# A change to a kernel

A Trainium2 kernel in Tile for eight cores. Each change is traced through the code before it is run; then its result is given, and at the end why.

## The inputs

From the reference program:

~~~python
kernel_name = 'mk_adj_resnorm_d2_adj_r2_e395fe'
~~~

The reference program's inputs, by name, type and shape, before any split over the cores:

~~~text
x: bfloat16 [4096, 128]
adj: bfloat16 [4096, 4096]
L0_gnn_W1: bfloat16 [128, 128]
L0_gnn_f1: bfloat16 [4096]
L0_gnn_W2: bfloat16 [128, 128]
L0_gnn_f2: bfloat16 [4096]
L1_gnn_W1: bfloat16 [128, 128]
L1_gnn_W2: bfloat16 [128, 128]
L1_gnn_Wf: bfloat16 [128, 128]
~~~

## The kernel

This version passes the check below.

~~~python
import concourse.bass as bass
import concourse.tile as tile
from concourse import mybir
from concourse.masks import make_identity
BF = mybir.dt.bfloat16
F32 = mybir.dt.float32
AF = mybir.ActivationFunctionType
ALU = mybir.AluOpType
ET = mybir.EngineType
GROUPS = [list(range(8))]
R = 8
T = 4
P = 128
BANK = 2048
def input_shard_spec():
    sh = ("core_a", "core_b", "hbm")
    return {
        "adj": (sh, None),
        "L0_gnn_f1": (sh,),
        "L0_gnn_f2": (sh,),
    }
def kernel(tc, ins, outs):
    nc = tc.nc
    out = outs[0]
    adj = ins["adj"]
    x = ins["x"]
    with (
        tc.sbuf_pool(name="sb", bufs=1) as sb,
        tc.psum_pool(name="pacc", bufs=1) as pacc,
        tc.psum_pool(name="psm", bufs=2) as psm,
        tc.psum_pool(name="flex", bufs=1) as flex,
    ):
        pid = nc.sync.partition_id()
        ident = sb.tile([P, P], BF, name="ident")
        make_identity(nc, ident[:])
        an = [sb.tile([P, R * 512], BF, name=f"an{t}") for t in range(T)]
        adj_v = adj[:, :].rearrange("(q t) j -> q t j", t=T)
        xs = sb.tile([P, R, T, P], BF, name="xs")
        xv = x[:, :].rearrange("(r p t) d -> p r t d", r=R, t=T)
        nc.sync.dma_start(out=an[0][:, 0:1024], in_=adj_v[:, 0, 0:1024])
        nc.scalar.dma_start(out=xs[:, 0:4], in_=xv[:, 0:4])
        nc.sync.dma_start(out=an[0][:, 1024:4096], in_=adj_v[:, 0, 1024:4096])
        nc.scalar.dma_start(out=xs[:, 4:8], in_=xv[:, 4:8])
        W = {}
        def load_w(n):
            W[n] = sb.tile([P, P], BF, name=n)
            nc.scalar.dma_start(out=W[n][:], in_=ins[n][:, :])
        f = {}
        def load_f(n):
            f[n] = sb.tile([P, T], BF, name=n)
            nc.scalar.dma_start(out=f[n][:], in_=ins[n][:].rearrange("(p t) -> p t", t=T))
        load_w("L0_gnn_W1")
        load_f("L0_gnn_f1")
        for t in range(1, T):
            for h in range(2):
                nc.sync.dma_start(
                    out=an[t][:, 2048 * h : 2048 * (h + 1)], in_=adj_v[:, t, 2048 * h : 2048 * (h + 1)])
        load_w("L0_gnn_W2")
        load_f("L0_gnn_f2")
        load_w("L1_gnn_W1")
        load_w("L1_gnn_W2")
        load_w("L1_gnn_Wf")
        xo = sb.tile([P, T, P], BF, name="xo")
        nc.sync.dma_start(out=xo[:], in_=x[bass.ds(pid * 512, 512), :].rearrange("(p t) d -> p t d", t=T))
        epst = sb.tile([P, 1], F32, name="epst")
        nc.vector.memset(epst[:], 1e-5)
        AT = sb.tile([P, T, R * T, P], BF, name="AT")
        S = [[sb.tile([P, R, P], BF, name=f"S{k}_{t}") for t in range(T)] for k in range(3)]
        XG = [sb.tile([P, R, 2 * P], BF, name=f"XG{t}") for t in range(T)]
        OG = [sb.tile([P, R, w * P], BF, name=f"OG{k}") for k, w in enumerate((2, 1, 1))]
        shared = [s[:] for k in S for s in k] + [s[:] for s in XG] + [s[:] for s in OG]
        def acc_tile(c, shape, name):
            if c < 2:
                return pacc.tile(shape, F32, tag=f"a{c}", name=name)
            return flex.tile(shape, F32, name=name, offset=BANK * c)
        with (
            tc.collective(replica_groups=GROUPS, shared_outs=shared, sems=len(shared)) as cc,
            tc.manual_schedule(engines={ET.PE}),
        ):
            nsem = [0]
            def gather(dst, src):
                k = nsem[0]
                nsem[0] += 1
                inc = cc.remote_dma_broadcast_einops(dst[:], src, remote_sem=cc.sems[k], repeat="R p f -> S p R f")
                cc.wait_inc(cc.sems[k], inc, acquire=[dst[:]])
            acc1 = {}
            npt = [0]
            def trans(t, g):
                i = npt[0]
                npt[0] += 1
                pt = flex.tile([P, 8, P], BF, name=f"pt{i}", offset=BANK * (i % 4))
                for k in range(8):
                    r, tt = 2 * g + k // 4, k % 4
                    nc.tensor.transpose(pt[:, k, :], an[t][:, 512 * r + tt : 512 * (r + 1) : T], ident[:])
                dst = AT[:, t, 8 * g : 8 * g + 8, :]
                if i % 2 == 0:
                    nc.vector.tensor_copy(dst, pt[:])
                else:
                    nc.scalar.copy(dst, pt[:])
            def m1(t, g):
                if g == 0:
                    acc1[t] = pacc.tile([P, P], F32, tag=f"a{t % 2}", name=f"acc1_{t}")
                for k in range(8):
                    kt = 8 * g + k
                    nc.tensor.matmul(acc1[t][:], lhsT=xs[:, kt // 4, kt % 4, :], rhs=AT[:, t, kt, :],
                                     start=(kt == 0), stop=(kt == 31))
            def fin_w(a, w, name, fb=None, t=0, relu=False):
                b = sb.tile([P, P], BF, name=name + "b")
                if relu:
                    nc.scalar.activation(b[:], a[:], AF.Relu)
                else:
                    nc.scalar.copy(b[:], a[:])
                ps = psm.tile([P, P], F32, tag="small", name=name + "p")
                nc.tensor.matmul(ps[:], lhsT=b[:], rhs=w, start=True, stop=True)
                s = sb.tile([P, P], BF, name=name + "s")
                if fb is not None:
                    nc.vector.tensor_tensor(out=s[:], in0=ps[:], in1=fb[:, t : t + 1].to_broadcast([P, P]), op=ALU.mult)
                else:
                    nc.vector.tensor_copy(s[:], ps[:])
                return s
            def fin1(t):
                s = fin_w(acc1[t], W["L0_gnn_W1"][:], f"f1_{t}", fb=f["L0_gnn_f1"], t=t)
                gather(S[0][t], s[:])
            seq = [(t, g) for t in range(T) for g in range(4)]
            LAG = 2
            pend = []
            for n, (t, g) in enumerate(seq):
                trans(t, g)
                if n >= LAG:
                    m1(*seq[n - LAG])
                    if pend:
                        fin1(pend.pop())
                    if seq[n - LAG][1] == 3:
                        pend.append(seq[n - LAG][0])
            for n in range(len(seq) - LAG, len(seq)):
                m1(*seq[n])
            fin1(3)
            G = sb.tile([P, P], BF, name="G")
            pg = psm.tile([P, P], F32, tag="small", name="pg")
            nc.tensor.matmul(pg[:], lhsT=W["L1_gnn_W1"][:], rhs=W["L1_gnn_W2"][:], start=True, stop=True)
            nc.vector.tensor_copy(G[:], pg[:])
            WfT = sb.tile([P, P], BF, name="WfT")
            pw = psm.tile([P, P], BF, tag="small", name="pw")
            nc.tensor.transpose(pw[:], W["L1_gnn_Wf"][:], ident[:])
            nc.vector.tensor_copy(WfT[:], pw[:])
            def blk(a, src, k, c, natural, start, stop):
                for r in range(R):
                    kt = 4 * r + k
                    st = start and r == 0
                    sp = stop and r == R - 1
                    if natural:
                        nc.tensor.matmul(a[:], lhsT=AT[:, c, kt, :], rhs=src[k][:, r, :], start=st, stop=sp)
                    else:
                        nc.tensor.matmul(a[:], lhsT=src[k][:, r, :], rhs=AT[:, c, kt, :], start=st, stop=sp)
            def bigpass(src, n, natural, fin):
                a = {c: acc_tile(c, [P, P], f"acc{n}_{c}") for c in range(2)}
                for k, c in [(0, 0), (1, 0), (0, 1), (1, 1), (2, 0), (2, 1), (3, 0)]:
                    blk(a[c], src, k, c, natural, k == 0, k == 3)
                blk(a[1], src, 3, 1, natural, False, True)
                fin(a[0], 0)
                a[2] = acc_tile(2, [P, P], f"acc{n}_2")
                blk(a[2], src, 0, 2, natural, True, False)
                fin(a[1], 1)
                for k in range(1, 4):
                    blk(a[2], src, k, 2, natural, False, k == 3)
                a[3] = acc_tile(3, [P, P], f"acc{n}_3")
                blk(a[3], src, 0, 3, natural, True, False)
                fin(a[2], 2)
                for k in range(1, 4):
                    blk(a[3], src, k, 3, natural, False, k == 3)
                fin(a[3], 3)
            def fin2(a, t):
                s = fin_w(a, W["L0_gnn_W2"][:], f"f2_{t}", relu=True)
                gather(S[1][t], s[:])
            def fin3(a, t):
                s = sb.tile([P, P], BF, name=f"f3_{t}s")
                nc.vector.tensor_tensor(
                    out=s[:], in0=a[:], in1=f["L0_gnn_f2"][:, t : t + 1].to_broadcast([P, P]), op=ALU.mult)
                gather(S[2][t], s[:])
            def layernorm(y, name, od):
                xn = sb.tile([P, P], od, name=name)
                st = sb.tile([P, 6], F32, name=name + "st")
                mv = sb.tile([P, 2], F32, name=name + "mv")
                sd = sb.tile([P, 1], F32, name=name + "sd")
                rs = sb.tile([P, 1], F32, name=name + "rs")
                nc.vector.bn_stats(st[:], y[:])
                nc.vector.bn_aggr(mv[:], st[:])
                nc.scalar.activation(sd[:], mv[:, 1:2], AF.Sqrt, bias=epst[:])
                nc.vector.reciprocal(rs[:], sd[:])
                nc.vector.tensor_scalar(xn[:], y[:], mv[:, 0:1], rs[:], op0=ALU.subtract, op1=ALU.mult)
                return xn
            xp = [sb.tile([P, 2 * P], BF, name=f"xp{t}") for t in range(T)]
            x1 = {}
            qT = sb.tile([P, T, P], BF, name="qT")
            def fin4(a, t):
                y = sb.tile([P, P], F32, name=f"y1_{t}")
                nc.vector.tensor_tensor(out=y[:], in0=a[:], in1=xo[:, t, :], op=ALU.add)
                x1[t] = layernorm(y, f"x1_{t}", F32)
                nc.vector.tensor_copy(xp[t][:, 0:P], x1[t][:])
                pxt = psm.tile([P, P], BF, tag="small", name=f"pxt{t}")
                nc.tensor.transpose(pxt[:], xp[t][:, 0:P], ident[:])
                nc.vector.tensor_copy(xp[t][:, P : 2 * P], pxt[:])
                gather(XG[t], xp[t][:])
                pq = psm.tile([P, P], F32, tag="small", name=f"pq{t}")
                nc.tensor.matmul(pq[:], lhsT=G[:], rhs=xp[t][:, P : 2 * P], start=True, stop=True)
                nc.scalar.copy(qT[:, t, :], pq[:])
            bigpass(S[0], 2, False, fin2)
            bigpass(S[1], 3, True, fin3)
            bigpass(S[2], 4, True, fin4)
            nz = [0]
            def zgroup(c0, nch, k, r0, nk):
                i = nz[0]
                nz[0] += 1
                z = flex.tile([P, nk, nch * P], F32, name=f"z{i}", offset=2 * BANK * (i % 2))
                for n in range(nk):
                    nc.tensor.matmul(z[:, n, :], lhsT=XG[k][:, r0 + n, P : 2 * P], rhs=qT[:, c0 : c0 + nch, :],
                                     start=True, stop=True)
                th = sb.tile([P, nk, nch, P], BF, tag=f"th{i % 3}", name=f"th_{i}")
                nc.scalar.activation(th[:].rearrange("p n c d -> p n (c d)"), z[:], AF.Tanh, scale=-0.5)
                pp = sb.tile([P, nk, nch, P], BF, tag=f"pp{i % 3}", name=f"pp_{i}")
                kt0 = 4 * r0 + k
                for c in range(nch):
                    nc.vector.tensor_tensor(
                        out=pp[:, :, c, :], in0=th[:, :, c, :],
                        in1=AT[:, c0 + c, kt0 : kt0 + 4 * (nk - 1) + 1 : 4, :], op=ALU.mult)
                return pp
            def accgroup(a, pp, k, r0, nk, first, last):
                for n in range(nk):
                    nc.tensor.matmul(a[:], lhsT=XG[k][:, r0 + n, 0:P], rhs=pp[:, n, :, :],
                                     start=first and n == 0, stop=last and n == nk - 1)
            work = []
            for b, (c0, nch, nk) in enumerate([(0, 2, 4), (2, 1, 8), (3, 1, 8)]):
                gs = [(k, r0) for k in range(T) for r0 in range(0, R, nk)]
                for i, (k, r0) in enumerate(gs):
                    work.append((b, c0, nch, k, r0, nk, i == 0, i == len(gs) - 1))
            accs = {}
            fincs = []
            def fin5(b, c0, nch):
                a = accs[b]
                ab = sb.tile([P, nch * P], BF, name=f"a5b{b}")
                nc.vector.tensor_copy(ab[:], a[:])
                ob = sb.tile([P, nch * P], BF, name=f"ob{b}")
                for c in range(nch):
                    t = c0 + c
                    ps = psm.tile([P, P], F32, tag="small", name=f"ps5_{t}")
                    nc.tensor.matmul(ps[:], lhsT=xp[t][:, P : 2 * P], rhs=WfT[:], start=True, stop=False)
                    nc.tensor.matmul(ps[:], lhsT=ab[:, c * P : (c + 1) * P], rhs=WfT[:], start=False, stop=True)
                    y = sb.tile([P, P], F32, name=f"y2_{t}")
                    nc.vector.tensor_tensor(out=y[:], in0=ps[:], in1=x1[t][:], op=ALU.add)
                    st = sb.tile([P, 6], F32, name=f"st2_{t}")
                    mv = sb.tile([P, 2], F32, name=f"mv2_{t}")
                    ve = sb.tile([P, 1], F32, name=f"ve2_{t}")
                    rs = sb.tile([P, 1], F32, name=f"rs2_{t}")
                    nc.vector.bn_stats(st[:], y[:])
                    nc.vector.bn_aggr(mv[:], st[:])
                    if b < 2:
                        nc.vector.tensor_scalar_add(ve[:], mv[:, 1:2], 1e-5)
                        nc.gpsimd.tensor_tensor(out=rs[:], in0=ve[:], in1=mh[:], op=ALU.pow)
                    else:
                        nc.scalar.activation(ve[:], mv[:, 1:2], AF.Sqrt, bias=epst[:])
                        nc.vector.reciprocal(rs[:], ve[:])
                    nc.vector.tensor_scalar(ob[:, c * P : (c + 1) * P], y[:], mv[:, 0:1], rs[:], op0=ALU.subtract, op1=ALU.mult)
                gather(OG[b], ob[:])
                ov = out[:, :].rearrange("(r p t) d -> p r t d", r=R, t=T)
                nc.sync.dma_start(out=ov[:, :, c0 : c0 + nch, :], in_=OG[b][:].rearrange("p r (c d) -> p r c d", c=nch))
            mh = sb.tile([P, 1], F32, name="mh")
            nc.vector.memset(mh[:], -0.5)
            LAG = 2
            pps = {}
            pend = []
            def acc_step(i):
                b, c0, nch, k, r0, nk, first, last = work[i]
                if first:
                    accs[b] = pacc.tile([P, nch * P], F32, tag=f"a{b % 2}", name=f"acc5_{b}")
                accgroup(accs[b], pps[i], k, r0, nk, first, last)
                if last:
                    pend.append((b, c0, nch))
            for i, (b, c0, nch, k, r0, nk, first, last) in enumerate(work):
                pps[i] = zgroup(c0, nch, k, r0, nk)
                if i >= LAG:
                    if pend:
                        p_ = pend.pop()
                        acc_step(i - LAG)
                        fin5(*p_)
                    else:
                        acc_step(i - LAG)
            for i in range(len(work) - LAG, len(work)):
                acc_step(i)
            fin5(*pend.pop())
~~~

## The check

Each version is built for the chip and then run in the instruction-level simulator with its race detector on. The run must end, and the outputs must be finite and agree with the reference within bounds. A version can fail by a data race, a semaphore race, a deadlock, NaN or inf, wrong values, a read of memory that it has not written, or a refusal by the build. The simulator fills memory that was never written with NaN and refuses most reads of bytes that still belong to an earlier tile. Tile gives a tile its slot at its first write; tiles of one tag take their slots in the order in which the code first writes them, while other ready work may be reordered; a deadlock over slots is found when the kernel is built.

## Change 1, to the kernel above

~~~diff
--- before.py
+++ after.py
@@ -30,68 +30,79 @@
         tc.psum_pool(name="psm", bufs=2) as psm,
         tc.psum_pool(name="flex", bufs=1) as flex,
     ):
-        pid = nc.sync.partition_id()
         ident = sb.tile([P, P], BF, name="ident")
         make_identity(nc, ident[:])
-        an = [sb.tile([P, R * 512], BF, name=f"an{t}") for t in range(T)]
+        an = sb.tile([P, T, R * 512], BF, name="an")
         adj_v = adj[:, :].rearrange("(q t) j -> q t j", t=T)
         xs = sb.tile([P, R, T, P], BF, name="xs")
         xv = x[:, :].rearrange("(r p t) d -> p r t d", r=R, t=T)
-        nc.sync.dma_start(out=an[0][:, 0:1024], in_=adj_v[:, 0, 0:1024])
-        nc.scalar.dma_start(out=xs[:, 0:4], in_=xv[:, 0:4])
-        nc.sync.dma_start(out=an[0][:, 1024:4096], in_=adj_v[:, 0, 1024:4096])
-        nc.scalar.dma_start(out=xs[:, 4:8], in_=xv[:, 4:8])
         W = {}
+        f = {}
+        xo = sb.tile([P, T, P], BF, name="xo")
+        def load_a(t0, t1, g0, g1):
+            nc.sync.dma_start(out=an[:, t0:t1, 1024 * g0 : 1024 * g1], in_=adj_v[:, t0:t1, 1024 * g0 : 1024 * g1])
+        def load_x(g):
+            nc.sync.dma_start(out=xs[:, 2 * g : 2 * g + 2], in_=xv[:, 2 * g : 2 * g + 2])
         def load_w(n):
             W[n] = sb.tile([P, P], BF, name=n)
-            nc.scalar.dma_start(out=W[n][:], in_=ins[n][:, :])
-        f = {}
+            nc.sync.dma_start(out=W[n][:], in_=ins[n][:, :])
         def load_f(n):
             f[n] = sb.tile([P, T], BF, name=n)
-            nc.scalar.dma_start(out=f[n][:], in_=ins[n][:].rearrange("(p t) -> p t", t=T))
-        load_w("L0_gnn_W1")
-        load_f("L0_gnn_f1")
-        for t in range(1, T):
-            for h in range(2):
-                nc.sync.dma_start(
-                    out=an[t][:, 2048 * h : 2048 * (h + 1)], in_=adj_v[:, t, 2048 * h : 2048 * (h + 1)])
-        load_w("L0_gnn_W2")
-        load_f("L0_gnn_f2")
-        load_w("L1_gnn_W1")
-        load_w("L1_gnn_W2")
-        load_w("L1_gnn_Wf")
-        xo = sb.tile([P, T, P], BF, name="xo")
-        nc.sync.dma_start(out=xo[:], in_=x[bass.ds(pid * 512, 512), :].rearrange("(p t) d -> p t d", t=T))
+            nc.sync.dma_start(out=f[n][:], in_=ins[n][:].rearrange("(p t) -> p t", t=T))
+        with tc.manual_schedule(engines={ET.SP}):
+            load_a(0, 1, 0, 1)
+            load_a(1, 3, 0, 1)
+            load_x(0)
+            load_a(0, 3, 1, 2)
+            load_x(1)
+            load_a(0, 3, 2, 3)
+            load_x(2)
+            load_a(0, 3, 3, 4)
+            load_x(3)
+            load_w("L0_gnn_W1")
+            load_f("L0_gnn_f1")
+            load_a(3, 4, 0, 2)
+            load_a(3, 4, 2, 4)
+            load_w("L0_gnn_W2")
+            load_f("L0_gnn_f2")
+            load_w("L1_gnn_W1")
+            load_w("L1_gnn_W2")
+            load_w("L1_gnn_Wf")
+            pid = nc.sync.partition_id()
+            nc.sync.dma_start(out=xo[:], in_=x[bass.ds(pid * 512, 512), :].rearrange("(p t) d -> p t d", t=T))
         epst = sb.tile([P, 1], F32, name="epst")
         nc.vector.memset(epst[:], 1e-5)
+        mh = sb.tile([P, 1], F32, name="mh")
+        nc.vector.memset(mh[:], -0.5)
         AT = sb.tile([P, T, R * T, P], BF, name="AT")
         S = [[sb.tile([P, R, P], BF, name=f"S{k}_{t}") for t in range(T)] for k in range(3)]
-        XG = [sb.tile([P, R, 2 * P], BF, name=f"XG{t}") for t in range(T)]
-        OG = [sb.tile([P, R, w * P], BF, name=f"OG{k}") for k, w in enumerate((2, 1, 1))]
-        shared = [s[:] for k in S for s in k] + [s[:] for s in XG] + [s[:] for s in OG]
+        XN = [sb.tile([P, R, P], BF, name=f"XN{t}") for t in range(T)]
+        XT = [sb.tile([P, R, P], BF, name=f"XT{t}") for t in range(T)]
+        OG = [sb.tile([P, R, 2 * P], BF, name="OG0")] + [sb.tile([64, R, 2 * P], BF, name=f"OG{k}") for k in (1, 2)]
+        shared = [s[:] for k in S for s in k] + [s[:] for s in XN + XT + OG]
         def acc_tile(c, shape, name):
             if c < 2:
                 return pacc.tile(shape, F32, tag=f"a{c}", name=name)
-            return flex.tile(shape, F32, name=name, offset=BANK * c)
+            return flex.tile(shape, F32, name=name, offset=BANK * (5 - c))
         with (
             tc.collective(replica_groups=GROUPS, shared_outs=shared, sems=len(shared)) as cc,
             tc.manual_schedule(engines={ET.PE}),
         ):
             nsem = [0]
-            def gather(dst, src):
+            def gather(dst, src, pat="R p f -> S p R f"):
                 k = nsem[0]
                 nsem[0] += 1
-                inc = cc.remote_dma_broadcast_einops(dst[:], src, remote_sem=cc.sems[k], repeat="R p f -> S p R f")
+                inc = cc.remote_dma_broadcast_einops(dst[:], src, remote_sem=cc.sems[k], repeat=pat)
                 cc.wait_inc(cc.sems[k], inc, acquire=[dst[:]])
             acc1 = {}
             npt = [0]
             def trans(t, g):
                 i = npt[0]
                 npt[0] += 1
-                pt = flex.tile([P, 8, P], BF, name=f"pt{i}", offset=BANK * (i % 4))
+                pt = flex.tile([P, 8, P], BF, name=f"pt{i}", offset=BANK * (i % 3))
                 for k in range(8):
                     r, tt = 2 * g + k // 4, k % 4
-                    nc.tensor.transpose(pt[:, k, :], an[t][:, 512 * r + tt : 512 * (r + 1) : T], ident[:])
+                    nc.tensor.transpose(pt[:, k, :], an[:, t, 512 * r + tt : 512 * (r + 1) : T], ident[:])
                 dst = AT[:, t, 8 * g : 8 * g + 8, :]
                 if i % 2 == 0:
                     nc.vector.tensor_copy(dst, pt[:])
@@ -99,7 +110,7 @@
                     nc.scalar.copy(dst, pt[:])
             def m1(t, g):
                 if g == 0:
-                    acc1[t] = pacc.tile([P, P], F32, tag=f"a{t % 2}", name=f"acc1_{t}")
+                    acc1[t] = acc_tile(t % 3, [P, P], f"acc1_{t}")
                 for k in range(8):
                     kt = 8 * g + k
                     nc.tensor.matmul(acc1[t][:], lhsT=xs[:, kt // 4, kt % 4, :], rhs=AT[:, t, kt, :],
@@ -121,19 +132,22 @@
             def fin1(t):
                 s = fin_w(acc1[t], W["L0_gnn_W1"][:], f"f1_{t}", fb=f["L0_gnn_f1"], t=t)
                 gather(S[0][t], s[:])
-            seq = [(t, g) for t in range(T) for g in range(4)]
-            LAG = 2
-            pend = []
-            for n, (t, g) in enumerate(seq):
-                trans(t, g)
-                if n >= LAG:
-                    m1(*seq[n - LAG])
-                    if pend:
-                        fin1(pend.pop())
-                    if seq[n - LAG][1] == 3:
-                        pend.append(seq[n - LAG][0])
-            for n in range(len(seq) - LAG, len(seq)):
-                m1(*seq[n])
+            for g in range(4):
+                for t in range(3):
+                    trans(t, g)
+                for t in range(3):
+                    m1(t, g)
+            trans(3, 0)
+            fin1(0)
+            trans(3, 1)
+            fin1(1)
+            m1(3, 0)
+            trans(3, 2)
+            fin1(2)
+            m1(3, 1)
+            trans(3, 3)
+            m1(3, 2)
+            m1(3, 3)
             fin1(3)
             G = sb.tile([P, P], BF, name="G")
             pg = psm.tile([P, P], F32, tag="small", name="pg")
@@ -177,113 +191,133 @@
                 nc.vector.tensor_tensor(
                     out=s[:], in0=a[:], in1=f["L0_gnn_f2"][:, t : t + 1].to_broadcast([P, P]), op=ALU.mult)
                 gather(S[2][t], s[:])
-            def layernorm(y, name, od):
-                xn = sb.tile([P, P], od, name=name)
+            def ln_stats(y, name, act):
                 st = sb.tile([P, 6], F32, name=name + "st")
                 mv = sb.tile([P, 2], F32, name=name + "mv")
-                sd = sb.tile([P, 1], F32, name=name + "sd")
+                ve = sb.tile([P, 1], F32, name=name + "ve")
                 rs = sb.tile([P, 1], F32, name=name + "rs")
-                nc.vector.bn_stats(st[:], y[:])
+                nc.vector.bn_stats(st[:], y)
                 nc.vector.bn_aggr(mv[:], st[:])
-                nc.scalar.activation(sd[:], mv[:, 1:2], AF.Sqrt, bias=epst[:])
-                nc.vector.reciprocal(rs[:], sd[:])
-                nc.vector.tensor_scalar(xn[:], y[:], mv[:, 0:1], rs[:], op0=ALU.subtract, op1=ALU.mult)
-                return xn
-            xp = [sb.tile([P, 2 * P], BF, name=f"xp{t}") for t in range(T)]
-            x1 = {}
+                if act:
+                    nc.scalar.activation(ve[:], mv[:, 1:2], AF.Sqrt, bias=epst[:])
+                    nc.vector.reciprocal(rs[:], ve[:])
+                else:
+                    nc.vector.tensor_scalar_add(ve[:], mv[:, 1:2], 1e-5)
+                    nc.gpsimd.tensor_tensor(out=rs[:], in0=ve[:], in1=mh[:], op=ALU.pow)
+                return mv, rs
+            x1 = sb.tile([P, T, P], BF, name="x1")
+            x1T = sb.tile([P, T, P], BF, name="x1T")
             qT = sb.tile([P, T, P], BF, name="qT")
-            def fin4(a, t):
-                y = sb.tile([P, P], F32, name=f"y1_{t}")
-                nc.vector.tensor_tensor(out=y[:], in0=a[:], in1=xo[:, t, :], op=ALU.add)
-                x1[t] = layernorm(y, f"x1_{t}", F32)
-                nc.vector.tensor_copy(xp[t][:, 0:P], x1[t][:])
+            def fin4a(a, t):
+                mv, rs = ln_stats(a[:], f"ln1_{t}", t < 3)
+                nc.vector.tensor_scalar(x1[:, t, :], a[:], mv[:, 0:1], rs[:], op0=ALU.subtract, op1=ALU.mult)
+                gather(XN[t], x1[:, t, :])
+            def fin4b(t):
                 pxt = psm.tile([P, P], BF, tag="small", name=f"pxt{t}")
-                nc.tensor.transpose(pxt[:], xp[t][:, 0:P], ident[:])
-                nc.vector.tensor_copy(xp[t][:, P : 2 * P], pxt[:])
-                gather(XG[t], xp[t][:])
+                nc.tensor.transpose(pxt[:], x1[:, t, :], ident[:])
+                nc.vector.tensor_copy(x1T[:, t, :], pxt[:])
+                gather(XT[t], x1T[:, t, :])
                 pq = psm.tile([P, P], F32, tag="small", name=f"pq{t}")
-                nc.tensor.matmul(pq[:], lhsT=G[:], rhs=xp[t][:, P : 2 * P], start=True, stop=True)
-                nc.scalar.copy(qT[:, t, :], pq[:])
+                nc.tensor.matmul(pq[:], lhsT=G[:], rhs=x1T[:, t, :], start=True, stop=True)
+                nc.vector.tensor_copy(qT[:, t, :], pq[:])
             bigpass(S[0], 2, False, fin2)
             bigpass(S[1], 3, True, fin3)
-            bigpass(S[2], 4, True, fin4)
+            a4 = {}
+            def b4(k, c):
+                if k == 0:
+                    a4[c] = acc_tile(c, [P, P], f"acc4_{c}")
+                    nc.tensor.matmul(a4[c][:], lhsT=ident[:], rhs=xo[:, c, :], start=True, stop=False)
+                blk(a4[c], S[2], k, c, True, False, k == 3)
+            for k, c in [(0, 0), (1, 0), (0, 1), (1, 1), (2, 0), (2, 1), (3, 0)]:
+                b4(k, c)
+            fin4a(a4[0], 0)
+            b4(3, 1)
+            fin4a(a4[1], 1)
+            for k in range(4):
+                b4(k, 2)
+            fin4a(a4[2], 2)
+            fin4b(0)
+            b4(0, 3)
+            b4(1, 3)
+            fin4b(1)
+            b4(2, 3)
+            b4(3, 3)
+            fin4a(a4[3], 3)
+            fin4b(2)
             nz = [0]
-            def zgroup(c0, nch, k, r0, nk):
+            def zgroup(c0, nch, q0, nq, k, r0, nk):
                 i = nz[0]
                 nz[0] += 1
-                z = flex.tile([P, nk, nch * P], F32, name=f"z{i}", offset=2 * BANK * (i % 2))
+                z = flex.tile([P, nk, nch, nq], F32, name=f"z{i}", offset=2 * BANK * (i % 2))
                 for n in range(nk):
-                    nc.tensor.matmul(z[:, n, :], lhsT=XG[k][:, r0 + n, P : 2 * P], rhs=qT[:, c0 : c0 + nch, :],
-                                     start=True, stop=True)
-                th = sb.tile([P, nk, nch, P], BF, tag=f"th{i % 3}", name=f"th_{i}")
-                nc.scalar.activation(th[:].rearrange("p n c d -> p n (c d)"), z[:], AF.Tanh, scale=-0.5)
-                pp = sb.tile([P, nk, nch, P], BF, tag=f"pp{i % 3}", name=f"pp_{i}")
+                    nc.tensor.matmul(z[:, n, :, :], lhsT=XT[k][:, r0 + n, :],
+                                     rhs=qT[:, c0 : c0 + nch, q0 : q0 + nq], start=True, stop=True)
+                th = sb.tile([P, nk, nch, nq], BF, tag=f"th{i % 3}", name=f"th_{i}")
+                nc.scalar.activation(th[:], z[:], AF.Tanh, scale=-0.5)
+                pp = sb.tile([P, nk, nch, nq], BF, tag=f"pp{i % 3}", name=f"pp_{i}")
                 kt0 = 4 * r0 + k
-                for c in range(nch):
-                    nc.vector.tensor_tensor(
-                        out=pp[:, :, c, :], in0=th[:, :, c, :],
-                        in1=AT[:, c0 + c, kt0 : kt0 + 4 * (nk - 1) + 1 : 4, :], op=ALU.mult)
+                nc.vector.tensor_tensor(
+                    out=pp[:].rearrange("p n c q -> p c n q"), in0=th[:].rearrange("p n c q -> p c n q"),
+                    in1=AT[:, c0 : c0 + nch, kt0 : kt0 + 4 * (nk - 1) + 1 : 4, q0 : q0 + nq], op=ALU.mult)
                 return pp
             def accgroup(a, pp, k, r0, nk, first, last):
                 for n in range(nk):
-                    nc.tensor.matmul(a[:], lhsT=XG[k][:, r0 + n, 0:P], rhs=pp[:, n, :, :],
+                    nc.tensor.matmul(a[:], lhsT=XN[k][:, r0 + n, :], rhs=pp[:, n, :, :],
                                      start=first and n == 0, stop=last and n == nk - 1)
             work = []
-            for b, (c0, nch, nk) in enumerate([(0, 2, 4), (2, 1, 8), (3, 1, 8)]):
+            blocks = [(0, 2, 0, 128, 4), (2, 2, 0, 64, 8), (2, 2, 64, 64, 8)]
+            for b, (c0, nch, q0, nq, nk) in enumerate(blocks):
                 gs = [(k, r0) for k in range(T) for r0 in range(0, R, nk)]
                 for i, (k, r0) in enumerate(gs):
-                    work.append((b, c0, nch, k, r0, nk, i == 0, i == len(gs) - 1))
+                    work.append((b, k, r0, i == 0, i == len(gs) - 1))
             accs = {}
-            fincs = []
-            def fin5(b, c0, nch):
+            ov = out[:, :].rearrange("(r p t) d -> p r t d", r=R, t=T)
+            def fin5(b):
+                c0, nch, q0, nq, nk = blocks[b]
                 a = accs[b]
-                ab = sb.tile([P, nch * P], BF, name=f"a5b{b}")
+                ab = sb.tile([P, nch, nq], BF, name=f"a5b{b}")
                 nc.vector.tensor_copy(ab[:], a[:])
-                ob = sb.tile([P, nch * P], BF, name=f"ob{b}")
-                for c in range(nch):
-                    t = c0 + c
-                    ps = psm.tile([P, P], F32, tag="small", name=f"ps5_{t}")
-                    nc.tensor.matmul(ps[:], lhsT=xp[t][:, P : 2 * P], rhs=WfT[:], start=True, stop=False)
-                    nc.tensor.matmul(ps[:], lhsT=ab[:, c * P : (c + 1) * P], rhs=WfT[:], start=False, stop=True)
-                    y = sb.tile([P, P], F32, name=f"y2_{t}")
-                    nc.vector.tensor_tensor(out=y[:], in0=ps[:], in1=x1[t][:], op=ALU.add)
-                    st = sb.tile([P, 6], F32, name=f"st2_{t}")
-                    mv = sb.tile([P, 2], F32, name=f"mv2_{t}")
-                    ve = sb.tile([P, 1], F32, name=f"ve2_{t}")
-                    rs = sb.tile([P, 1], F32, name=f"rs2_{t}")
-                    nc.vector.bn_stats(st[:], y[:])
-                    nc.vector.bn_aggr(mv[:], st[:])
-                    if b < 2:
-                        nc.vector.tensor_scalar_add(ve[:], mv[:, 1:2], 1e-5)
-                        nc.gpsimd.tensor_tensor(out=rs[:], in0=ve[:], in1=mh[:], op=ALU.pow)
-                    else:
-                        nc.scalar.activation(ve[:], mv[:, 1:2], AF.Sqrt, bias=epst[:])
-                        nc.vector.reciprocal(rs[:], ve[:])
-                    nc.vector.tensor_scalar(ob[:, c * P : (c + 1) * P], y[:], mv[:, 0:1], rs[:], op0=ALU.subtract, op1=ALU.mult)
-                gather(OG[b], ob[:])
-                ov = out[:, :].rearrange("(r p t) d -> p r t d", r=R, t=T)
-                nc.sync.dma_start(out=ov[:, :, c0 : c0 + nch, :], in_=OG[b][:].rearrange("p r (c d) -> p r c d", c=nch))
-            mh = sb.tile([P, 1], F32, name="mh")
-            nc.vector.memset(mh[:], -0.5)
+                ob = sb.tile([P, nch * nq], BF, name=f"ob{b}")
+                if b == 0:
+                    parts = [(ab[:, c, :], x1T[:, c0 + c, :]) for c in range(nch)]
+                else:
+                    parts = [(ab[:].rearrange("p c q -> p q c"),
+                              x1T[:, c0 : c0 + nch, q0 : q0 + nq].rearrange("p c q -> p q c"))]
+                for c, (lhs, xt) in enumerate(parts):
+                    ps = psm.tile([P, P], F32, tag="small", name=f"ps5_{b}_{c}")
+                    nc.tensor.matmul(ps[:], lhsT=xt, rhs=WfT[:], start=True, stop=False)
+                    nc.tensor.matmul(ps[:], lhsT=xt, rhs=ident[:], start=False, stop=False)
+                    nc.tensor.matmul(ps[:], lhsT=lhs, rhs=WfT[:], start=False, stop=True)
+                    mv, rs = ln_stats(ps[:], f"ln2_{b}_{c}", b == 2)
+                    nc.vector.tensor_scalar(ob[:, c * P : (c + 1) * P], ps[:], mv[:, 0:1], rs[:], op0=ALU.subtract, op1=ALU.mult)
+                if b == 0:
+                    gather(OG[b], ob[:])
+                else:
+                    gather(OG[b], ob[:], pat="R (p w) d -> S p R (w d)")
+                nc.sync.dma_start(out=ov[q0 : q0 + nq, :, c0 : c0 + nch, :],
+                                  in_=OG[b][:].rearrange("p r (c d) -> p r c d", c=nch))
             LAG = 2
             pps = {}
             pend = []
             def acc_step(i):
-                b, c0, nch, k, r0, nk, first, last = work[i]
+                b, k, r0, first, last = work[i]
+                c0, nch, q0, nq, nk = blocks[b]
                 if first:
-                    accs[b] = pacc.tile([P, nch * P], F32, tag=f"a{b % 2}", name=f"acc5_{b}")
+                    accs[b] = pacc.tile([P, nch, nq], F32, tag=f"a{b % 2}", name=f"acc5_{b}")
                 accgroup(accs[b], pps[i], k, r0, nk, first, last)
                 if last:
-                    pend.append((b, c0, nch))
-            for i, (b, c0, nch, k, r0, nk, first, last) in enumerate(work):
-                pps[i] = zgroup(c0, nch, k, r0, nk)
+                    pend.append(b)
+            for i, (b, k, r0, first, last) in enumerate(work):
+                c0, nch, q0, nq, nk = blocks[b]
+                pps[i] = zgroup(c0, nch, q0, nq, k, r0, nk)
+                if i == 3:
+                    fin4b(3)
                 if i >= LAG:
-                    if pend:
-                        p_ = pend.pop()
-                        acc_step(i - LAG)
-                        fin5(*p_)
-                    else:
-                        acc_step(i - LAG)
+                    done = list(pend)
+                    pend.clear()
+                    acc_step(i - LAG)
+                    for d in done:
+                        fin5(d)
             for i in range(len(work) - LAG, len(work)):
                 acc_step(i)
-            fin5(*pend.pop())
+            fin5(pend.pop())
~~~

### Trace

1. Hunks in order.
   - Loads: `an` becomes one tile [128, 4, 4096]. All loads move to the SP queue, inside `tc.manual_schedule(engines={ET.SP})`. `pid` is now read just before its use.
   - `mh` moves up beside `epst`.
   - `XG` splits into `XN` and `XT`. `OG1` and `OG2` become [64, 8, 256].
   - `acc_tile` uses flex offset `BANK * (5 - c)`. `gather` takes `pat`.
   - `pt` cycles three banks. `acc1[t]` comes from `acc_tile(t % 3, ...)`. The first pass is reordered.
   - Layernorm 1 reads PSUM directly, with `xo` added by an identity matmul. `fin4` splits into `fin4a` and `fin4b`.
   - `zgroup`, `work` and `fin5` change to query blocks (c 0–1, q 0–127), (c 2–3, q 0–63) and (c 2–3, q 64–127). Residual 2 is an identity matmul.

2. Loads. For j groups g=0..3, rows t=0,1,2 are covered by `load_a(0, 1, 0, 1)`, `load_a(1, 3, 0, 1)` and the three `load_a(0, 3, g, g+1)`. Row t=3 is covered by `(3, 4, 0, 2)` and `(3, 4, 2, 4)`. `load_x(0..3)` covers r=0..7. `trans(t, g)` reads columns 512r+tt for r=2g, 2g+1, that is 1024g to 1024(g+1), exactly one load's span. Every byte has a writer. The weights, the factors and `xo` keep their names. `an` still totals 32 KiB per partition.

3. Does the manual SP order create a cycle? Those DMAs write fresh tiles from DRAM inputs and wait on no engine's result. `pid` is read before the slice that uses it. The order closes.

4. PSUM layout. pacc has two banks, psm two, flex four. `acc_tile(2)` gives offset 3·2048 (flex bank 3) and `acc_tile(3)` gives 2·2048 (bank 2). `pt` has i%3, banks 0 to 2, each 8·128·2 = 2048 bytes. So `acc1_2` in bank 3 is live across the whole interleaved pass without meeting any `pt`. Trips: g=0 issues pt0, 1, 2, then m1(0..2, 0); pt3 reuses bank 0 after its copy into AT. The last is pt15 in bank 0.

5. `acc1_3` is `acc_tile(0)`, tag a0, the slot of `acc1_0`. PE order is trans(3,0), fin1(0), trans(3,1), fin1(1), m1(3,0). `fin_w` reads `acc1_0` by ScalarE before the f1_0 matmul, which PE passes before m1(3,0). No slot cycle. m1(3,0..3) each follow trans(3,g): trans(3,1) precedes m1(3,1), trans(3,3) precedes m1(3,3).

6. Could `bigpass` meet an old tenant? `acc2_2` takes bank 3 after fin1(2) has read `acc1_2`, and `acc2_3` takes bank 2 after pt14's copy. Both readers are earlier in the code and depend on nothing later. In pass 4, `b4(0, c)` opens with `start=True` on the identity matmul, then `blk(..., False, k == 3)` accumulates, stopping at r=7 of k=3. Each open group has its own bank, so the zero-region rule in the Trainium skill's PSUM page is kept. identityᵀ·xo equals xo, so the residual is right.

7. `fin4a(t)` runs bn_stats and tensor_scalar from PSUM with one tensor input, which VectorE may do. For t=3 the pow runs on GpSimd over `ve` and `mh`, both SBUF, and `mh` is set early. `x1` is bf16 now, a rounding of the residual only.

8. z tiles: block 0 is 4·2·128·4 = 4096 bytes, blocks 1 and 2 are 8·2·64·4 = 4096 bytes. Each matmul output is 1024 or 512 bytes, never crossing a bank. z0 covers banks 0–1. z1 covers banks 2–3, where `acc4_3` and `acc4_2` lived. Does z1 wait on something behind it? It waits on fin4a(2) and fin4a(3), both earlier; the pow of fin4a(3) depends only on `acc4_3` and `mh`. `fin4b(3)` comes after z3 in PE order, but it only needs `x1[:, 3, :]`. No cycle shows.

9. Reads of the late gather. work[0..7] is (k, r0) = (0,0),(0,4),…,(3,4). `XT[3]` is first read by z6, and `fin4b(3)` at i==3 comes first. `XN[3]` is first read by acc_step(6) at i=8. qT rows 2 and 3 are first read at z8; fin4b(2) and fin4b(3) wrote them. z0 reads qT rows 0–1, written by fin4b(0) and fin4b(1).

10. `gather` counts: S 12, XN 4, XT 4, OG 3 = 23, equal to `len(shared)`. Each semaphore index is used once, each destination once. No wait shares increments.

11. Tail slots. acc_step(7) at i=9 ends block 0; at i=10 acc_step(8) writes `acc5_1` (a1), then fin5(0). At i=14 acc_step(12) writes `acc5_2` (a0), whose old tenant `acc5_0` was copied in fin5(0) at i=10. fin5(1) follows, and fin5(2) comes at the end with `pend` holding only 2. `pp` tag i%3: pp3 needs accgroup(0), issued at i=2. Clear.

12. Elementwise operands. `tensor_tensor` now takes p, c, n, q: three free dims. The skill page on DVE scalar operands calls tensor_tensor's layout three 3-D patterns, and the SBUF page puts partitions in a separate channel count, so it fits. The c and n steps of `AT[:, c0:c0+2, kt0::4, q0:...]` are 4096 and 512 elements, and kt0+4·7 stays at most 31. th, pp and AT agree in order after the rearrangement.

13. Values of fin5, blocks 1 and 2. lhsT `ab` as p q c gives output row 2q+c, and `x1T` is rearranged the same way, so all three matmuls share row order. lhsT=x1T, rhs=ident yields x1. `ob` is [128, 128]. The stationary operand has two free dims, 64 by step 1 and 2 by step nq or 128; 128 columns total. The operand encoding allows several element steps; no printed line forbids it.

14. The pattern `"R (p w) d -> S p R (w d)"`: source row 2p+w goes to OG[p, R, 128w+d], with p=64, w=2, d=128, which fits [64, 8, 256]. Then `ov[q0:q0+64, :, 2:4, :]` takes p=q and c=w: output row r·512+4q+t. Correct as algebra. Does the source step partitions in a later dim? The skill's DMA page warns that such an SBUF-side pattern mis-addresses. How the einops helper lowers the pattern is not printed; it may issue w separately or build descriptors itself. No failure can be read from the lines; it remains the main risk.

15. Output DMA for block 0 writes all q for t 0–1; blocks 1 and 2 write disjoint q halves for t 2–3. All 4096 rows are written once, with each `OG` acquired by `wait_inc` first.

16. Weighing: PSUM reuse, slot order, semaphores and indices all close. The riskiest access is the partition-splitting gather; its algebra is closed by `ov[q0 : q0 + nq, :, c0 : c0 + nch, :]` matching [64, 8, 2, 128], its lowering is not visible. Second is the three-dim stationary operand. The forecast is a pass, with a refusal or wrong values from the gather as the alternatives.

Verdict before the run: it passes the check (chance of passing: 76 in 100).

### Result

The version was refused by the build.

~~~text
AssertionError: matmul: the stationary operand (lhsT) lowers to [[512, 128], [1, 64], [128, 2]], which must be a [K, M] pattern with exactly one free dimension (got 3 dims including the partition dim); slice or rearrange lhsT so its free dims merge (the compiler back end: "RHS AP can only have one free dimension")
~~~

## Trying a fix

The build refuses a stationary operand whose free dims do not merge. In `[[512, 128], [1, 64], [128, 2]]`, 512 is a partition row of `x1T` (T·P), `[1, 64]` is q and `[128, 2]` is c. So it is the new `xt` of `fin5` for blocks 1 and 2, `x1T[...].rearrange("p c q -> p q c")`, first met in `fin5(1)`. Step 13 allowed two free dims. The neighbouring `ab[:].rearrange("p c q -> p q c")` has the same slip: `[1, 64], [64, 2]`. A rearranged view moves no bytes. Row order 2q+c is needed by the gather's `(p w)`, so both operands have to be stored q-major, giving 128 contiguous columns. Changing the gather to c-major order would not help: in `x1T`, steps 128 and 1 over 2 and 64 still do not merge. Block 0 already uses contiguous slices.

~~~diff
--- before.py
+++ after.py
@@ -276,12 +276,15 @@
                 c0, nch, q0, nq, nk = blocks[b]
                 a = accs[b]
-                ab = sb.tile([P, nch, nq], BF, name=f"a5b{b}")
-                nc.vector.tensor_copy(ab[:], a[:])
                 ob = sb.tile([P, nch * nq], BF, name=f"ob{b}")
                 if b == 0:
+                    ab = sb.tile([P, nch, nq], BF, name=f"a5b{b}")
+                    nc.vector.tensor_copy(ab[:], a[:])
                     parts = [(ab[:, c, :], x1T[:, c0 + c, :]) for c in range(nch)]
                 else:
-                    parts = [(ab[:].rearrange("p c q -> p q c"),
-                              x1T[:, c0 : c0 + nch, q0 : q0 + nq].rearrange("p c q -> p q c"))]
+                    ab = sb.tile([P, nq, nch], BF, name=f"a5b{b}")
+                    nc.vector.tensor_copy(ab[:], a[:].rearrange("p c q -> p q c"))
+                    xq = sb.tile([P, nq, nch], BF, name=f"xq{b}")
+                    nc.vector.tensor_copy(xq[:], x1T[:, c0 : c0 + nch, q0 : q0 + nq].rearrange("p c q -> p q c"))
+                    parts = [(ab[:].rearrange("p q c -> p (q c)"), xq[:].rearrange("p q c -> p (q c)"))]
                 for c, (lhs, xt) in enumerate(parts):
                     ps = psm.tile([P, P], F32, tag="small", name=f"ps5_{b}_{c}")
~~~

Both stationary operands become one run of 128 elements in row order 2q+c, so the refusal goes and the values stay those intended. The VectorE copies carry the permutation. `xq1` and `xq2` add 256 bytes per partition each, and their copies wait only for `x1T`. No PSUM tile, semaphore or PE position changes. The remaining risk is the gather with `(p w)`, which the build had not reached; its lowering is not printed. Chance of passing: 77 in 100.

The patched version was refused by the build.

~~~text
ValueError: Too many unknown variables in group ["p", "w"]
~~~

### A second try, on top of the first

The stationary refusal is gone: the build now gets past the matmuls of `fin5(1)` and stops at the gather behind them, a fault the first one hid. The group `["p", "w"]` is in `"R (p w) d -> S p R (w d)"`, which change 1 added. The source `ob` has 128 rows, and nothing in the pattern or the call says whether that is 64·2 or another product; a group can have only one unknown size. Both calls, b=1 and b=2, have it. No printed line shows a size argument, and splitting rows in a source view would step partitions in a later dim, against the Trainium skill's page "DMA: Bandwidth & Descriptors". So the repair gathers with the plain pattern into `[P, R, P]`, as the `S` tiles do. Rows are kept as 64c+q, and each c is stored from its own half of the partitions.

~~~diff
--- before.py
+++ after.py
@@ -79,5 +79,5 @@
         XN = [sb.tile([P, R, P], BF, name=f"XN{t}") for t in range(T)]
         XT = [sb.tile([P, R, P], BF, name=f"XT{t}") for t in range(T)]
-        OG = [sb.tile([P, R, 2 * P], BF, name="OG0")] + [sb.tile([64, R, 2 * P], BF, name=f"OG{k}") for k in (1, 2)]
+        OG = [sb.tile([P, R, 2 * P], BF, name="OG0")] + [sb.tile([P, R, P], BF, name=f"OG{k}") for k in (1, 2)]
         shared = [s[:] for k in S for s in k] + [s[:] for s in XN + XT + OG]
         def acc_tile(c, shape, name):
@@ -90,8 +90,8 @@
         ):
             nsem = [0]
-            def gather(dst, src, pat="R p f -> S p R f"):
+            def gather(dst, src):
                 k = nsem[0]
                 nsem[0] += 1
-                inc = cc.remote_dma_broadcast_einops(dst[:], src, remote_sem=cc.sems[k], repeat=pat)
+                inc = cc.remote_dma_broadcast_einops(dst[:], src, remote_sem=cc.sems[k], repeat="R p f -> S p R f")
                 cc.wait_inc(cc.sems[k], inc, acquire=[dst[:]])
             acc1 = {}
@@ -282,9 +282,9 @@
                     parts = [(ab[:, c, :], x1T[:, c0 + c, :]) for c in range(nch)]
                 else:
-                    ab = sb.tile([P, nq, nch], BF, name=f"a5b{b}")
-                    nc.vector.tensor_copy(ab[:], a[:].rearrange("p c q -> p q c"))
-                    xq = sb.tile([P, nq, nch], BF, name=f"xq{b}")
-                    nc.vector.tensor_copy(xq[:], x1T[:, c0 : c0 + nch, q0 : q0 + nq].rearrange("p c q -> p q c"))
-                    parts = [(ab[:].rearrange("p q c -> p (q c)"), xq[:].rearrange("p q c -> p (q c)"))]
+                    ab = sb.tile([P, nch, nq], BF, name=f"a5b{b}")
+                    nc.vector.tensor_copy(ab[:], a[:])
+                    xq = sb.tile([P, nch, nq], BF, name=f"xq{b}")
+                    nc.vector.tensor_copy(xq[:], x1T[:, c0 : c0 + nch, q0 : q0 + nq])
+                    parts = [(ab[:].rearrange("p c q -> p (c q)"), xq[:].rearrange("p c q -> p (c q)"))]
                 for c, (lhs, xt) in enumerate(parts):
                     ps = psm.tile([P, P], F32, tag="small", name=f"ps5_{b}_{c}")
@@ -294,10 +294,12 @@
                     mv, rs = ln_stats(ps[:], f"ln2_{b}_{c}", b == 2)
                     nc.vector.tensor_scalar(ob[:, c * P : (c + 1) * P], ps[:], mv[:, 0:1], rs[:], op0=ALU.subtract, op1=ALU.mult)
+                gather(OG[b], ob[:])
                 if b == 0:
-                    gather(OG[b], ob[:])
-                else:
-                    gather(OG[b], ob[:], pat="R (p w) d -> S p R (w d)")
-                nc.sync.dma_start(out=ov[q0 : q0 + nq, :, c0 : c0 + nch, :],
-                                  in_=OG[b][:].rearrange("p r (c d) -> p r c d", c=nch))
+                    nc.sync.dma_start(out=ov[q0 : q0 + nq, :, c0 : c0 + nch, :],
+                                      in_=OG[b][:].rearrange("p r (c d) -> p r c d", c=nch))
+                else:
+                    for c in range(nch):
+                        nc.sync.dma_start(out=ov[q0 : q0 + nq, :, c0 + c, :],
+                                          in_=OG[b][c * nq : (c + 1) * nq, :, :])
             LAG = 2
             pps = {}
~~~

Every gather now has the form that the build already takes for `S`. Both stationary operands stay single runs of 128, and row 64c+q is stored to output row r·512+4(q0+q)+2+c, so all 4096 rows are written once. `len(shared)` stays 23, and `OG1` and `OG2` shrink to 2 KiB per partition. Two DMAs per block write disjoint rows after the acquire. What remains is the part of the check not yet reached: slots, races and values. Chance of passing: 82 in 100.

The patched version passed the check.

The pass confirms that both refusals are gone, in the simulator's check and not on a chip. The patch cures both faults: the operands are stored contiguously, and the gather has no split left to size. It gives up the [64, 8, 256] layout of `OG1` and `OG2`: blocks 1 and 2 each need two output DMAs, with 256-byte rows where c=0 and c=1 shared 512-byte runs. The hunks of the second try were not run separately. One sentence of that try goes too far: the refused call does pass `dst[:]`, which is `OG[b]` of shape [64, 8, 256], so a reader can infer p = 64. The message shows that the build did not size the group from it.

## Why change 1 failed

Two rules decide the case. The first is in the build's message: a stationary operand has exactly one free dimension, once its free dims are merged. The kernel before the change kept to it: each `lhsT` is a contiguous slice or a whole tile. The strided `an[t][:, 512 * r + tt : 512 * (r + 1) : T]` that it transposes also has only one free dimension, so a step above 1 is not the fault.

The second comes from the second refusal: a grouped name pair in a gather's pattern needs all but one of its sizes known. Before the change every gather used `"R p f -> S p R f"`, which groups nothing.

On a chip. The build refuses this version, so no program exists and nothing reaches a chip.

The trace in hindsight. Step 13 went wrong. It formed the right shape, "64 by step 1 and 2 by step nq or 128", and then closed with "no printed line forbids it", which takes the absence of a rule as permission. The SBUF page's several step pairs describe tensor operands in general; the trace did not ask what a weight load needs. The tensor engine page gives the stationary operand as 128×128 and, in its fast-weight-load row, speaks of one column step. The stationary operands in the passing kernel, such as `AT[:, c, kt, :]` or `G[:]`, have one free dimension.

Step 16 ranked this operand second, behind the partition-splitting gather. Both were refused, the operand first because its matmuls are built before that gather. Step 14 worked out the gather's algebra with w=2 and looked for the risk in the lowering. It did not ask where the call states w, and the second refusal came from that, before any lowering could be judged. The patched version needs no such size.

Step 2's "exactly one load's span" is wrong for t=3, where each of the two loads covers two groups of 1024 columns. Every byte still has a writer, so the slip decides nothing.

Step 11's "pp3 needs accgroup(0), issued at i=2" holds, since `acc_step(0)` comes before the next trip's `zgroup`.

To carry over. When a change passes a rearranged view as lhsT to a matmul without DoubleRow, write its [step, count] list and check that the free dims merge into one; such a stationary operand with two free dims that do not merge is refused by this build. Slice it to one free dimension, or let a copy fill a tile in which the free dims merge. When a pattern splits a dimension, also find the place that states the size of the split; the shape of the destination did not serve as one here.
